# A change to a kernel

A Trainium2 kernel in raw Bass. Each change is traced through the code before it is run; then its result is given, and at the end why.

## The inputs

From the reference program:

~~~python
kernel_name = 'mk_sandwich_d1_jaxref_r4_83e46d'
_drawn_inputs = setup_inputs
def setup_inputs(seed: int=0):
    np.random.seed(seed)
    _w = jnp.asarray
    def _L0_attn_setup():
        import jax, jax.numpy as jnp
        import numpy as np
        D_MODEL = 256
        NUM_HEADS = 16
        HEAD_DIM = D_MODEL // NUM_HEADS
        key = jax.random.key(seed)
        ks = jax.random.split(key, 5)
        B, S = (1, 1024)
        scale = 0.02
        return {'x': jax.random.normal(ks[0], (B, S, D_MODEL), dtype=jnp.float32), 'w_q': jax.random.normal(ks[1], (D_MODEL, D_MODEL), dtype=jnp.float32) * scale, 'w_k': jax.random.normal(ks[2], (D_MODEL, D_MODEL), dtype=jnp.float32) * scale, 'w_v': jax.random.normal(ks[3], (D_MODEL, D_MODEL), dtype=jnp.float32) * scale, 'w_o': jax.random.normal(ks[4], (D_MODEL, D_MODEL), dtype=jnp.float32) * scale}
    _L0_attn_in = _L0_attn_setup()
    def _L0_ffn_setup():
        import jax, jax.numpy as jnp
        import numpy as np
        DIM = 256
        def _reference_tuple_inner(x, W_r, W_k, W_v, mu_r, mu_k):
            B, T, C = x.shape
            x_prev = jnp.concatenate([jnp.zeros((B, 1, C), x.dtype), x[:, :-1, :]], axis=1)
            xr = mu_r * x + (1.0 - mu_r) * x_prev
            xk = mu_k * x + (1.0 - mu_k) * x_prev
            r = jax.nn.sigmoid(jnp.einsum('btc,dc->btd', xr, W_r))
            k = jnp.einsum('btc,dc->btd', xk, W_k)
            k_act = jnp.square(jax.nn.relu(k))
            out = r * jnp.einsum('btc,dc->btd', k_act, W_v)
            new_state = x[:, -1, :]
            return (out, new_state)
        key = jax.random.key(seed)
        ks = jax.random.split(key, 6)
        B, T, C = (8, 512, DIM)
        x = jax.random.normal(ks[0], (B, T, C), dtype=jnp.float32)
        s = 1.0 / np.sqrt(C)
        W_r = jax.random.uniform(ks[1], (C, C), jnp.float32, -s, s)
        W_k = jax.random.uniform(ks[2], (C, C), jnp.float32, -s, s)
        W_v = jax.random.uniform(ks[3], (C, C), jnp.float32, -s, s)
        mu_r = jax.random.uniform(ks[4], (C,), jnp.float32)
        mu_k = jax.random.uniform(ks[5], (C,), jnp.float32)
        return {'x': x, 'W_r': W_r, 'W_k': W_k, 'W_v': W_v, 'mu_r': mu_r, 'mu_k': mu_k}
    _L0_ffn_in = _L0_ffn_setup()
    _d = {'L0_attn_x': _L0_attn_in['x'], 'L0_attn_w_q': _L0_attn_in['w_q'], 'L0_attn_w_k': _L0_attn_in['w_k'], 'L0_attn_w_v': _L0_attn_in['w_v'], 'L0_attn_w_o': _L0_attn_in['w_o'], 'L0_ffn_W_r': _L0_ffn_in['W_r'], 'L0_ffn_W_k': _L0_ffn_in['W_k'], 'L0_ffn_W_v': _L0_ffn_in['W_v'], 'L0_ffn_mu_r': _L0_ffn_in['mu_r'], 'L0_ffn_mu_k': _L0_ffn_in['mu_k']}
    _x0 = _d['L0_attn_x']
    _d['L0_attn_x'] = jax.random.normal(jax.random.fold_in(jax.random.key(seed), 1), (8, 1024, 256), dtype=_x0.dtype)
    del _x0
    return _d
def setup_inputs(seed=0):
    import zlib
    import numpy as np
    out = dict(_drawn_inputs(seed))
    spreads = {}
    factors = {}
    for name, (base, spread) in spreads.items():
        noise = np.random.default_rng([zlib.crc32(name.encode()), seed]).standard_normal(out[name].shape)
        drawn = base * np.exp(spread * noise) if base else spread * noise
        out[name] = jnp.asarray(drawn.astype(out[name].dtype))
    for name, factor in factors.items():
        out[name] = (out[name] * factor).astype(out[name].dtype)
    return out
~~~

## The kernel

This version passes the check below. Parts that the changes do not touch are left out, as marked.

~~~python
from contextlib import ExitStack
import itertools
import concourse.bass as bass
import numpy as np
from concourse import mybir
F32 = mybir.dt.float32
F32R = mybir.dt.float32r
I32 = mybir.dt.int32
ALU = mybir.AluOpType
ACT = mybir.ActivationFunctionType
AX = mybir.AxisListType
B, S, D, H = 8, 1024, 256, 16
# ... lines 13 to 18 left out
ROWS, SHIFT = 50, 48
W_NAMES = ("wq", "wk", "wv", "wo", "wkf", "wvf", "wr")
UNITS = 2 * B
STEPS = 32 * UNITS
# ... lines 23 to 37 left out
SPREAD_AT = (12, 18, 26)
FIRST_SPREADS = {1: [(1, (0,), (0,))], 2: [(1, (1,), (0,))], 5: [(1, (1,), (1,))], 6: [(2, (0,), (0,))], 7: [(2, (1,), (0,))],
                 9: [(2, (1,), (1,))], 10: [(3, (0, 1), (0,))], 11: [(3, (1,), (1,))],
                 16: [(qd, (0,), (1,)) for qd in range(4)]}
# ... lines 42 to 56 left out
def plan():
    halves = [[None, None] for _ in range(STEPS)]
# ... lines 59 to 71 left out
    for i, (u, word) in begins.items():
# ... lines 73 to 77 left out
        for row, steps in ((0, at), (1, then)):
            for part, j in enumerate(steps):
                halves[j][row] = ((word, batch), 2 if len(steps) < 2 else part)
# ... lines 81 to 84 left out
    for i in range(STEPS):
        end = []
        if halves[i][1] and halves[i][1][1]:
            end.append((halves[i][1][0], 0))
# ... lines 89 to 94 left out
    return halves, turns, ends, rests
# ... lines 96 to 153 left out
    for word, before in (("k00", "y0"), ("k10", "y1"), ("r0", "z00"), ("v0", "z01"), ("r1", "z10"), ("v1", "z11")):
# ... lines 155 to 176 left out
    def wait_ge(self, *names):
        highest = {}
        for name in names:
            sem, value = self.events.of(name)
            if sem is not None and value > highest.get(sem.name, (None, 0))[1]:
                highest[sem.name] = sem, value
        for key, (sem, value) in highest.items():
            if value > self.passed.get(key, 0):
                self.passed[key] = value
                self.engine.wait_ge(sem, value)
def sandwich_kernel(nc, x, wpack, consts, out):
    with ExitStack() as ctx:
# ... lines 189 to 209 left out
        T = [sb(f"T{i}", [128, 512]) for i in range(2)]
# ... lines 211 to 245 left out
        heads = [(b, qd, hf, kt) for b in range(B) for hf in range(2) for qd in range(4) for kt in range(8)]
# ... lines 247 to 250 left out
        def place(w):
            n = W_NAMES.index(w)
# ... lines 253 to 273 left out
        def weights_here(w):
            return "weights_in", W_NAMES.index(w) // 2
        def part_of(piece):
            def buffer(p):
                return "QK".index(p[0][0]) if p[1] else SENT.index(p[0]) % 3
            mine = [p for p in pieces if p[0][0] in "QK" and buffer(p) == buffer(piece)]
            at = mine.index(piece)
            return buffer(piece), mine[at - 1] if at else None
        def in_quad(b, qd, i, n):
            if b == qd == 0 and not (i == 0 and n == 1):
                return [("direct", i, p, n) for p in range(2)]
            return [("in_quad", b, qd, i, n)]
        def whole_of(w, c, cols=slice(0, 256)):
            at = 512 * (W_NAMES.index(w) - 3) + 256 * c
# ... lines 288 to 293 left out
        def rows_of(a):
            return slice(64 * a, 64 * a + 64) if a < 2 else slice(0, 128)
        def in_order(kind, terms):
            return sorted(terms, key=lambda one: one[1][kind in "DE"])
        def moving_of(word, n):
            kind, at = word[0], [int(d) for d in word[1:]]
            name = dict(Q="wq", K="wk", V="wv", y="wo", k="wkf", r="wr", v="wvf").get(kind)
            w = None if name is None else W_NAMES.index(name)
            src = dict(Q=xnT, K=xnT, V=xnT, D=xnT, E=xnT, y=cT, k=C, r=Bf, v=C)[kind]
            terms = list(itertools.product(range(2), TERMS))
            def operand(j, c, cols, rows):
                if src is xnT:
                    return src[j][rows, c, cols]
                return src[j][rows, c * 512 + cols.start:c * 512 + cols.stop]
            at_first = kind in "DE" or (word, n) == ("Q00", 0)
            def of(rows):
                if kind in "QKkDE":
                    mt = at[0]
                    cols = slice(0, 512) if kind == "k" else slice(at[1] * 512, at[1] * 512 + 512)
                    for k, (c, (i, j)) in enumerate(in_order(kind, terms) if at_first else terms):
                        if kind in "DE":
                            t = "DE".index(kind)
                            still = Bf[i][rows, 512 * t + 256 * c + 128 * mt:512 * t + 256 * c + 128 * mt + 128]
                        else:
                            still = (WH, WL)[i][rows, w, c, mt * 128:mt * 128 + 128]
                        yield slice(0, 512), still, operand(j, c, cols, rows), k == 0, k == 5
                else:
                    for k, (t, (c, (i, j))) in enumerate(itertools.product(range(2), terms)):
                        tokens = slice((2 * at[0] + t) * 128, (2 * at[0] + t) * 128 + 128)
                        yield (slice(t * 256, t * 256 + 256), operand(i, c, tokens, rows), (WH, WL)[j][rows, w, c, :],
                               k == 0, k % 6 == 5)
            return of
        def tensor(e):
# ... lines 327 to 363 left out
            def alone(piece):
# ... lines 365 to 372 left out
                terms = in_order(word[0], list(itertools.product(range(2), TERMS)))
# ... lines 374 to 394 left out
            def halves(enough=99.0):
# ... lines 396 to 411 left out
            def maxima(b, qd, hf, i):
# ... lines 413 to 416 left out
                with e.If(flags[0]):
# ... lines 418 to 423 left out
                    wait_all(e, in_quad(b, qd, 0, hf) + in_quad(b, qd, 1, 0) + in_quad(b, qd, 1, 1)
                             + [("rows", 0), ("rows", 1)])
                    for u in range(16):
                        a, pair, qt = u // 8, u // 4 % 2, 4 * hf + u % 4
                        rows = slice(64 * a, 64 * a + SHIFT)
                        if u >= 2:
                            e.wait_ge(top_dve, 19 * n + u - 1)
                        for kh in range(2):
                            ins = e.matmul(PS[u % 2][:, kh, :], QS[qd][rows, pair, qt * 128:qt * 128 + 128],
                                           KS[qd][rows, pair, kh * 512:kh * 512 + 512], start=True, stop=True)
# ... lines 434 to 438 left out
            def score(i, j):
                b, qd, hf, kt = heads[i]
                pair, a = j // 2, j % 2
                p.wait_ge(("rows", 0), ("rows", 1))
                if b == qd == hf == 0:
                    p.wait_ge(("flag",), in_quad(b, qd, 0, hf)[pair], in_quad(b, qd, 1, kt // 4)[pair])
                else:
                    p.wait_ge(*in_quad(b, qd, 0, hf), *in_quad(b, qd, 1, kt // 4))
                if freed[i, j]:
                    p.wait_ge(freed[i, j])
                rows = slice(64 * a, 64 * a + ROWS)
                e.matmul(PM[bank[i, j]], KS[qd][rows, pair, kt * 128:kt * 128 + 128],
                         QS[qd][rows, pair, hf * 512:hf * 512 + 512], start=True, stop=True) \
# ... lines 452 to 459 left out
            def values(i):
                b, qd, hf, kt = heads[i]
# ... lines 462 to 464 left out
                for j in range(4):
                    ins = e.matmul(PO[32 * j:32 * j + 17, :], V[b % 2][:, kt, 4 * qd + j, :], PT[i % 3][:, j, :],
                                   start=(kt == 0), stop=(kt == 7))
                ins.then_inc(*up(pe_wrote, ("values", i)))
            def period(i):
# ... lines 470 to 475 left out
                halves(.1)
# ... lines 477 to 481 left out
                halves(.55)
                if ahead:
# ... lines 484 to 486 left out
                    halves(1.25)
                    for one in ahead[1:3]:
                        score(*one)
                halves()
# ... lines 491 to 497 left out
            def tail_y_begins(g):
                piece, w = (f"y{g}", u), W_NAMES.index("wo")
# ... lines 500 to 502 left out
                for t in range(2):
                    tokens = slice((2 * g + t) * 128, (2 * g + t) * 128 + 128)
# ... lines 505 to 537 left out
            def tail_k(g):
                for mt in range(2):
                    piece = (f"k{g}{mt}", u)
                    p.wait_ge(freed[piece])
                    for c in range(2):
                        p.wait_ge(("xk", u, g, c))
                        e.matmul(PM[bank[piece]][:, 0:256],
                                 whole_of("wkf", c, slice(128 * mt, 128 * mt + 128)), group(mixes, 0, g, c),
                                 start=(c == 0), stop=(c == 1)) \
                            .then_inc(*up(pe_wrote, ("piece" if c else "k_first", piece)))
            def tail_gate(word, g):
# ... lines 549 to 554 left out
                for t in range(2):
                    for c in range(2):
                        rows = group(mixes, 1, g, c, t) if word == "r" else group(acts, 0, g, c, t)
                        m = PM[v_bank(g, t) if word == "v" else bank[piece]]
                        ins = e.matmul(m[:, 256 * t:256 * t + 256], rows, whole_of("wr" if word == "r" else "wvf", c),
# ... lines 560 to 567 left out
            warmed = itertools.count()
# ... lines 569 to 591 left out
            for i in range(PAIRED):
# ... lines 593 to 596 left out
                halves()
# ... lines 598 to 617 left out
        def scalar(e):
# ... lines 619 to 628 left out
            def parted(w):
                n = W_NAMES.index(w)
# ... lines 631 to 633 left out
            def first(word):
# ... lines 635 to 641 left out
                elif word[0] in "DE":
                    pr, n = at
                    dst, cols = (QS, KS)["DE".index(word[0])][0], slice(512 * n, 512 * n + 512)
                    for a in range(2):
                        rows = slice(64 * a, 64 * a + SHIFT)
                        e.activation(dst[rows, pr, cols], m[rows, :], ACT.Copy) \
# ... lines 648 to 669 left out
            def last_outputs(g):
                for h in range(2):
                    x_ = slice(256 * h, 256 * h + 256)
# ... lines 673 to 677 left out
            for i in range(2):
                cols = slice(512 * i, 512 * i + 512)
# ... lines 680 to 748 left out
        def vector(e):
            p = Program(e, events)
            named = itertools.count()
# ... lines 752 to 762 left out
            def ln1_means(b, g):
                cols = slice(4 * g, 4 * g + 4)
# ... lines 765 to 777 left out
            def parted(w):
                n = W_NAMES.index(w)
# ... lines 780 to 787 left out
            def top(b, qd, hf, i):
# ... lines 789 to 818 left out
            def after_T(piece, stage, head=False):
                word, b = piece
                g, c = int(word[1]), int(word[2])
                cols, m = slice(g * 512, g * 512 + 512), PM[bank[piece]]
# ... lines 823 to 835 left out
            def turned_at(piece):
                return TURNS.index(piece)
            def after_QK(piece, stage, head=False):
                (hi, lo), m, before = parts[part_of(piece)[0]], PM[bank[piece]], part_of(piece)[1]
                if not head:
                    p.wait_ge(("piece", piece))
                    if before:
                        p.wait_ge(("stored", before))
                    e.tensor_copy(hi.bitcast(F32R), m[:, :]).then_inc(*note(("hi", piece)))
                lower(lo.bitcast(F32R), m[:, :], hi, ("hi", piece), ("bank", piece), ("lo", piece))
            def after_DE(piece, stage, head=True):
                word, _ = piece
                i, pr, n = "DE".index(word[0]), int(word[1]), int(word[2])
                cols, dst, m = slice(n * 512, n * 512 + 512), (QS, KS)[i][0], PM[bank[piece]]
                if word == "E11":
                    for a in range(2):
                        rows = slice(64 * a, 64 * a + SHIFT)
                        p.wait_ge(("piece", piece))
                        e.tensor_copy(dst[rows, pr, cols], m[rows, :]).then_inc(*note(("hi", piece, a)))
                for a in range(2):
                    rows = slice(64 * a + 32 * i, 64 * a + 32 * i + 16)
                    lower(dst[rows, pr, cols], m[rows, :], dst[rows, pr, cols].bitcast(F32), ("hi", piece, 1),
# ... lines 858 to 866 left out
            def after_quad(piece, stage):
                g = piece[1]
                at, qd, u = T[g % 2], g % 4, g // 4
                odd, m = qd % 2, qd // 2
# ... lines 871 to 882 left out
                elif stage == 2:
                    cols = slice(512 * m, 512 * m + 512)
# ... lines 885 to 891 left out
            def last_quad():
                g = STEPS // 8 - 1
                at = T[g % 2]
                def turned(h):
                    x_ = slice(256 * h, 256 * h + 256)
                    p.wait_ge(("last_On", h), ("T_read", g - 2))
                    e.transpose(at[:, x_], On[:, x_]).then_inc(*note(("last_turned", h)))
                def divided(h):
                    x_, y = slice(256 * h, 256 * h + 256), slice(8 * h, 8 * h + 8)
# ... lines 901 to 916 left out
            def after_y(piece, stage):
                (word, u), g = piece, int(piece[0][1])
                hf, ts = u % 2, slice(2 * g, 2 * g + 2)
# ... lines 920 to 950 left out
            def after_z(piece, stage):
                (word, u), c = piece, int(piece[0][1])
                m = PM[bank[piece]]
                if stage == 0:
                    p.wait_ge(("piece", piece))
                    if u:
                        p.wait_ge(("product", u - 1, 1))
                    else:
                        p.wait_ge(*[("stored", (w, 0)) for w in SENT if SENT.index(w) % 3 == 2][-1:])
                    e.tensor_copy(Z[:, c, 1:513], m[:, :]).then_inc(*note(("bank", piece), ("Z", u, c)))
                    if u % 2 == 0:
                        if u:
                            p.wait_ge(("product", u - 1, 1))
# ... lines 964 to 973 left out
                elif stage < 3:
                    c, both = stage - 1, slice((stage - 1) * 512, stage * 512)
# ... lines 976 to 981 left out
                else:
                    c, both = stage - 3, slice((stage - 3) * 512, (stage - 2) * 512)
# ... lines 984 to 989 left out
            def last_mix(u):
                both = [slice(0, 512), slice(512, 1024)]
# ... lines 992 to 1007 left out
            def after_k(piece, stage):
# ... lines 1009 to 1015 left out
                for t in range(2):
                    r, cols = scratch[(1 + 4 * u + 2 + t) % 3][:, :], slice(512 * t, 512 * t + 512)
# ... lines 1018 to 1027 left out
            def after_v(piece, stage):
                (word, u), g = piece, int(piece[0][1])
                cols = slice(512 * g, 512 * g + 512)
                if stage == 0:
                    sg = Z[:, :, :].rearrange("p a b -> p (a b)")[:, g * 512:g * 512 + 512]
                    p.wait_ge(("piece", piece), ("sig", u, g), ("xk", u, 0), ("xk", u, 1))
                    e.scalar_tensor_tensor(out=A[:, cols], in0=sg, scalar=1.0, in1=PM[bank[piece]][:, :], op0=ALU.add,
                                           op1=ALU.mult).then_inc(*note(("bank", piece), ("product", u, g)))
                    norm_stats("v", u, g, lambda t: At[:, 2 * g + t, :], ("product", u, g))
# ... lines 1037 to 1048 left out
            for i in range(2):
                cols = slice(512 * i, 512 * i + 512)
# ... lines 1051 to 1084 left out
            for i in range(STEPS):
# ... lines 1086 to 1097 left out
                if hf == 1 and s in LN1_AT and b + 2 < B:
                    k = LN1_AT.index(s)
                    (ln1_stats, ln1_norm)[k % 2](b + 2, k // 2)
            u = UNITS - 1
            def tail_stats(what, g, src, *waits):
                ts = slice(2 * g, 2 * g + 2)
# ... lines 1104 to 1108 left out
            def tail_y_added(g):
                piece, ts = (f"y{g}", u), slice(2 * g, 2 * g + 2)
# ... lines 1111 to 1136 left out
            def tail_product(g, t):
                n, to = 2 * g + t, group(acts, 1, g, t)
                p.wait_ge(("piece", (f"v{g}", u)) if t else ("v_first", g), ("sig", u, g))
                e.scalar_tensor_tensor(out=to, in0=gates[:, 512 * g + 256 * t:512 * g + 256 * t + 256], scalar=1.0,
                                       in1=PM[v_bank(g, t)][:, 256 * t:256 * t + 256], op0=ALU.subtract,
                                       op1=ALU.mult).then_inc(*note(("product", u, g, t)))
                p.wait_ge(("product", u, g, t))
# ... lines 1144 to 1178 left out
        def gpsimd(e):
            p = Program(e, events)
            def rsqrt(what, u, g):
                ts = slice(2 * g, 2 * g + 2)
# ... lines 1183 to 1187 left out
            def ln1_rsqrt(b, g):
                cols = slice(4 * g, 4 * g + 4)
# ... lines 1190 to 1192 left out
            def after(piece, stage):
                word, n = piece
                if word == "quad":
                    if stage == 2:
                        u, m = n // 4, n % 4 // 2
                        cols = slice(512 * m, 512 * m + 512)
# ... lines 1199 to 1203 left out
                elif word[0] == "z" and 0 < stage < 3:
                    c = stage - 1
                    cols = slice(512 * c, 512 * c + 512)
# ... lines 1207 to 1214 left out
                elif word[0] == "v" and stage == 0:
                    rsqrt("v", n, int(word[1]))
                elif word[0] == "v":
                    g, hf = int(word[1]), n % 2
                    ts = slice(2 * g, 2 * g + 2)
                    p.wait_ge(("v", n, g, 1))
                    p.wait_ge(("off_taken", n, g))
                    e.tensor_tensor(xB[hf][:, ts, :], xB[hf][:, ts, :], At[:, ts, :], ALU.add) \
                        .then_inc(*up(pool_wrote, ("added", n, g)))
            e.memset(ones[:, :], 1.0).then_inc(*up(pool_wrote, ("ones",)))
            e.memset(half[:, :], -0.5).then_inc(*up(pool_wrote, ("half_set",)))
            for i in range(2):
                e.memset(PT[i][0:2, :, :], 1.0 - i).then_inc(*up(pool_wrote, ("line", i)))
            def lower_part(w):
                n = W_NAMES.index(w)
                hi, lo = (X[:, n, :, :].rearrange("p a b -> p (a b)") for X in (WH, WL))
                p.wait_ge(("parted_hi", w))
                e.tensor_tensor(lo, place(w), hi.bitcast(F32), ALU.subtract).then_inc(*up(pool_wrote, ("parted", w)))
            ln1_rsqrt(0, 0)
            lower_part("wv")
            ln1_rsqrt(0, 1)
            lower_part("wq")
            lower_part("wk")
            for i in range(STEPS):
                u, s = i // 32, i % 32
                b, hf = u // 2, u % 2
                for piece, stage in ENDS[i] + RESTS[i]:
                    after(piece, stage)
                if u == 0 and s in (4, 6):
                    ln1_rsqrt(1, s // 2 - 2)
                if hf == 1 and s in LN1_AT[::2] and b + 2 < B:
                    ln1_rsqrt(b + 2, LN1_AT.index(s) // 2)
            u = UNITS - 1
            def tail_rsqrt(what, g):
                ts = slice(2 * g, 2 * g + 2)
                p.wait_ge((what, "v", u, g))
                e.tensor_tensor(rsh[:, ts], veh[:, ts], half[:, 0:2], ALU.pow).then_inc(*up(pool_wrote, (what, "r", u, g)))
            def off_taken(g):
                for n in (2 * g, 2 * g + 1):
                    p.wait_ge(("xn2", u, g, 1), ("off", u, g))
                    e.tensor_scalar(xB[1][:, n, :], xB[1][:, n, :], gsm[:, n:n + 1], None, ALU.subtract) \
                        .then_inc(*up(pool_wrote, ("off_taken" if n % 2 else "off_first", u, g)))
            p.wait_ge(("whole",))
            e.tensor_scalar(whole[:, 1024:1536], whole[:, 1024:1536], 0.5, None, ALU.mult) \
                .then_inc(*up(pool_wrote, ("halved", "whole")))
            tail_rsqrt("y", 0)
            tail_rsqrt("y", 1)
            tail_rsqrt("xn2", 0)
            tail_rsqrt("xn2", 1)
            off_taken(0)
            off_taken(1)
            for g, t in itertools.product(range(2), range(2)):
                n = 2 * g + t
                p.wait_ge(("v", "v", u, g, t))
                e.tensor_tensor(rsh[:, n:n + 1], veh[:, n:n + 1], half[:, 0:1], ALU.pow) \
                    .then_inc(*up(pool_wrote, ("v", "r", u, g, t)))
        def sync(e):
            p = Program(e, events)
            flags = []
            lately = {0: [], 1: []}
            named = itertools.count()
            def load_xa(b):
                for g in range(0 if b else 1, 2):
                    if b:
                        p.wait_ge(("piece", ("T11", b - 1)))
                    e.dma_start(xA[:, 4 * g:4 * g + 4, :],
                                x[b, g * 512:g * 512 + 512, :].rearrange("(t p) c -> p t c", p=128)) \
                        .then_inc(*up(xa_in[g], ("xA", b, g), by=16))
            def load_xb(u):
                b, hf = u // 2, u % 2
                p.wait_ge(("out", u - 2) if u >= 2 else ("parted", "wvf"))
                e.dma_start(xB[hf][:, :, :], x[b, hf * 512:hf * 512 + 512, :].rearrange("(t p) c -> p t c", p=128)) \
                    .then_inc(*up(xb_in[hf], ("xB", u), by=16))
            def store(piece):
                word, b = piece
                i, mt, n = "QK".index(word[0]), int(word[1]), int(word[2])
                u = part_of(piece)[0]
                for j in range(2):
                    p.wait_ge((("hi", "lo")[j], piece), *(lately[mt] if b else ()))
                    e.dma_start(scr[i, 8 * mt:8 * mt + 8, i ^ j ^ 1, :, n * 512:n * 512 + 512], parts[u][j]) \
                        .then_inc(*up(part_stored[u], *([("stored", piece)] if j else [("stored_hi", piece)]), by=16))
            def spread(b, qd, tensors=(0, 1), halves=(0, 1), counter=None):
                counter = counter or quad_in[qd]
                cols = slice(512 * halves[0], 512 * halves[-1] + 512)
                for i in tensors:
                    dst, runs = ((QS, Q_RUNS), (KS, K_RUNS))[i]
                    for a, (slot, j, n) in itertools.product(range(2), runs):
                        p.wait_ge(*[("stored", (f"{'QK'[i]}{qd // 2}{h}", b)) for h in halves], ("rows", 1))
                        if b:
                            p.wait_ge(("values", 64 * (b - 1) + 32 + 8 * qd + 7))
                        name = next(named)
                        e.dma_start(
                            dst[qd][64 * a + 16 * slot:64 * a + 16 * (slot + n), :, cols].bitcast(F32),
                            scr[i, 4 * qd + a:4 * qd + 4:2, j:j + n, :, cols].rearrange("h j r n -> (j r) h n")) \
                            .then_inc(*up(counter, ("spread", name), by=16))
                up(counter, ("spread_all", name), *[("in_quad", b, qd, i, n) for i in tensors for n in halves], by=0)
                lately[qd // 2] = (lately[qd // 2] + [("spread_all", name)])[-2:]
            def top(qd, hf, i):
                n = i // 8
                if not flags:
                    p.wait_ge(("flag",))
                    flags.append(e.value_load(flag[0:1, 0:1], min_val=0, max_val=1))
                with e.If(flags[0]):
                    e.wait_ge(top_dve, 19 * n + 19)
                    wait_all(e, [("rows", 0), ("rows", 1)])
                    for a, pair, t in itertools.product(range(2), range(2), range(2)):
                        at, row = 64 * a + SHIFT + t, 8 * a + 4 * pair
                        e.dma_start(QS[qd][at:at + 1, pair, 512 * hf:512 * hf + 512].bitcast(F32)
                                    .rearrange("a (q n) -> a q n", n=128), (top_hi, top_lo)[t][row:row + 4, :]).then_inc(top_sp, 16)
            first = list(first_in)
            e.dma_start(xA[:, 0:2, :], x[0, 0:256, :].rearrange("(t p) c -> p t c", p=128)) \
                .then_inc(*up(xa_in[0], ("xA", 0, 0), by=16))
            e.dma_start(ident[:, :], consts[:, 0:128]).then_inc(*up(ident_in, ("ident",), by=16))
            e.dma_start(wide, wpack[:, 3588:4612]).then_inc(*up(wide_in, ("wide_in",), by=16))
            load_xa(0)
            e.dma_start(mask[:, :], consts[:, 128:256]).then_inc(*up(consts_in, ("mask",), by=16))
            e.dma_start(mu[:, :], wpack[:, 3584:3588]).then_inc(*up(consts_in, ("consts",), by=16))
            e.dma_start(xb_flat[0], wpack[:, 1024:2048]).then_inc(*up(weights_in[1], ("weights_in", 1), by=16))
            e.dma_start(xb_flat[1], wpack[:, 2048:3072]).then_inc(*up(weights_in[2], ("weights_in", 2), by=16))
            e.dma_start(T[0][:, :], wpack[:, 3072:3584]).then_inc(*up(weights_in[3], ("weights_in", 3), by=16))
            for qd, i, a in itertools.product(range(4), range(2), range(2)):
                p.wait_ge(("line", 0), ("line", 1))
                e.dma_start((KS, QS)[i][qd][64 * a + SHIFT:64 * a + SHIFT + 2, :, :].bitcast(F32)
                            .rearrange("s p n -> s (p n)"), PT[i][0:2, :, :].rearrange("s j n -> s (j n)")) \
                    .then_inc(*up(rows_in if qd else rows0_in, ("row", qd, i, a), by=16))
            up(rows0_in, ("rows", 0), by=0)
            up(rows_in, ("rows", 1), by=0)
            load_xa(1)
            top(0, 0, 0)
            store(("Q00", 0))
            for i in range(STEPS):
                u, s = i // 32, i % 32
                b, hf = u // 2, u % 2
                if i % 8 == 7 and i + 1 < STEPS:
                    top(heads[i + 1][1], heads[i + 1][2], i + 1)
                if s == 12:
                    load_xb(u)
                for (word, n), stage in ENDS[i]:
                    if word[0] in "QK":
                        store((word, n))
                for (word, n), stage in RESTS[i]:
                    if word == "v1" and stage == 1:
                        p.wait_ge(("added", n, 0), ("added", n, 1))
                        e.dma_start(out[n // 2, n % 2 * 512:n % 2 * 512 + 512, :].rearrange("(t p) c -> p t c", p=128),
                                    xB[n % 2][:, :, :]).then_inc(*up(out_stored[n % 2], ("out", n), by=16))
                if i == STEPS - 16:
                    p.wait_ge(("piece", ("T11", B - 1)))
                    e.dma_start(whole, wpack[:, 1536:3584]).then_inc(*up(whole_in, ("whole",), by=16))
                if u == 0:
                    for work in FIRST_SPREADS.get(s, ()):
                        spread(0, *work, first.pop())
                if b + 2 < B and (hf, s) == (0, 20):
                    load_xa(b + 2)
                if b + 1 < B and hf == 1 and s in SPREAD_AT:
                    spread(b + 1, SPREAD_AT.index(s))
                if b + 1 < B and hf == 1 and s == 31:
                    spread(b + 1, 3)
            u = UNITS - 1
            for n in range(4):
                p.wait_ge(("added", u, n // 2, n % 2))
                e.dma_start(out[B - 1, 512 + n * 128:512 + n * 128 + 128, :], xB[1][:, n, :]) \
                    .then_inc(*up(out_stored[1], ("out", u, n), by=16))
            for w in range(3):
                p.wait_ge(("stored", [q for q in pieces if q[0][0] in "QK" and part_of(q)[0] == w][-1]))
            p.wait_ge(("out", u - 1), ("out", u, 3))
        for engine in (tensor, scalar, vector, gpsimd, sync):
            engine(Blank())
        events.counting, events.values = False, {}
        program = ctx.enter_context(nc.Block())
        program.sync(sync)
        program.gpsimd(gpsimd)
        program.scalar(scalar)
        program.vector(vector)
        program.tensor(tensor)
def kernel(**inputs):
    import numpy as _np
    import concourse.bacc as _bacc
    from concourse import mybir as _mybir
    from concourse.bass_utils import run_bass_kernel_spmd as _run
    def rows(a, order=_np.arange(256)):
        return _np.ascontiguousarray(_np.asarray(a).T[order].reshape(2, 128, 256).transpose(1, 0, 2)).reshape(128, 512)
    names = ["L0_attn_w_q", "L0_attn_w_k", "L0_attn_w_v", "L0_attn_w_o", "L0_ffn_W_k", "L0_ffn_W_v",
             "L0_ffn_W_r"]
    mus = [_np.asarray(inputs[n]).reshape(2, 128).T for n in ("L0_ffn_mu_r", "L0_ffn_mu_k")]
    turned = _np.arange(256).reshape(2, 2, 4, 16).transpose(0, 2, 1, 3).reshape(256)
    packed = [rows(inputs[n], turned) if n == "L0_attn_w_o" else rows(inputs[n]) for n in names]
    p = _np.arange(128)
    heads = (p[:64].reshape(4, 1, 16) + _np.zeros((1, 4, 1), int)).reshape(256)
    wide = [w.reshape(128, 2, 256)[:, :, heads].reshape(128, 512) for w in packed[0:2]]
    wpack = _np.ascontiguousarray(_np.concatenate(packed + mus + wide, axis=1))
    consts = _np.concatenate([(p[:, None] == p[None, :]), (p[:, None] // 16 == p[None, :] // 16)],
                             axis=1).astype(_np.float32)
    arrays = {"x_dram": _np.ascontiguousarray(inputs["L0_attn_x"]), "w_dram": wpack, "c_dram": consts}
    nc = _bacc.Bacc("TRN2", target_bir_lowering=False, num_devices=1, dynamic_dma_scratch_size=256)
    args = [nc.dram_tensor(n, a.shape, _mybir.dt.from_np(a.dtype), kind="ExternalInput").ap()
            for n, a in arrays.items()]
    args.append(nc.dram_tensor("out_dram", (B, S, D), _mybir.dt.float32, kind="ExternalOutput").ap())
    sandwich_kernel(nc, *args)
    r = _run(nc, [arrays], core_ids=[0])
    return _np.asarray(r.results[0]["out_dram"])
~~~

## The check

Each version is built for the chip and then run in the instruction-level simulator with its race detector on. The run must end, and the outputs must be finite and agree with the reference within bounds. A version can fail by a data race, a semaphore race, a deadlock, NaN or inf, wrong values, a read of memory that it has not written, or a refusal by the build. The simulator fills memory that was never written with NaN and refuses most reads of bytes that still belong to an earlier tile. The race detector takes semaphore waits and drains, with what follows from them, as order. Queue order serves between TensorE's matmuls and transposes, except in the row-tile case below; on another engine it does not order a compute instruction's write after an earlier compute instruction's read, whatever the distance. It also counts as data races, when nothing orders them, two engines on one PSUM bank and 32-partition quadrant, reads included; two matmuls from different row tiles of one tiling mode into one bank and quadrant; and two Pool instructions in which different Q7 cores both read or both write the same 16 partitions, the cores being counted from each operand's start partition. A wait on an engine's compute instruction covers its earlier compute instructions. Most reads of SBUF or PSUM bytes last written under another tensor's name are refused, padding included.

## Change 1, to the kernel above

~~~diff
--- before.py
+++ after.py
@@ -1308,7 +1308,7 @@
                             scr[i, 4 * qd + a:4 * qd + 4:2, j:j + n, :, cols].rearrange("h j r n -> (j r) h n")) \
                             .then_inc(*up(counter, ("spread", name), by=16))
                 up(counter, ("spread_all", name), *[("in_quad", b, qd, i, n) for i in tensors for n in halves], by=0)
-                lately[qd // 2] = (lately[qd // 2] + [("spread_all", name)])[-2:]
+                lately[qd // 2] = (lately[qd // 2] + [("spread_all", name)])[-4:]
             def top(qd, hf, i):
                 n = i // 8
                 if not flags:
@@ -1366,9 +1366,11 @@
                 if b + 2 < B and (hf, s) == (0, 20):
                     load_xa(b + 2)
                 if b + 1 < B and hf == 1 and s in SPREAD_AT:
-                    spread(b + 1, SPREAD_AT.index(s))
+                    for n in range(2):
+                        spread(b + 1, SPREAD_AT.index(s), halves=(n,))
                 if b + 1 < B and hf == 1 and s == 31:
-                    spread(b + 1, 3)
+                    for n in range(2):
+                        spread(b + 1, 3, halves=(n,))
             u = UNITS - 1
             for n in range(4):
                 p.wait_ge(("added", u, n // 2, n % 2))
~~~

### Trace

1. Hunk 1: `lately[qd // 2]` keeps four `("spread_all", name)` entries instead of two. Hunk 2: for batches 1 to 7, the spreads of quads 0 to 2 (`SPREAD_AT`, s = 12, 18, 26) and of quad 3 (s = 31) become two calls each, `halves=(0,)` then `halves=(1,)`. Touched: `QS[qd]`, `KS[qd]`, `scr`, semaphore `quad_in[qd]`, the names `in_quad` and `spread_all`, and the number of DMAs on the sync queue.

2. Shapes. `cols = slice(512 * halves[0], 512 * halves[-1] + 512)` gives 0:512 for n = 0 and 512:1024 for n = 1. Destination and source use the same `cols`, and together the calls cover 0:1024. Batch 0 already passes one-half lists such as `(1, (0,), (0,))`, so the form is a legal one. No bytes are lost or written twice.

3. Loop variable. Does the `n` of the new loop disturb anything? Inside `spread`, `n` is local. In `sync`, `n` is used as a comprehension or loop target each time (`for (word, n), stage in ENDS[i]`, `for n in range(4)`), so it is rebound before use. Closed.

4. Waits before the DMAs. The half 0 call waits for `("stored", (Q or K, qd // 2, 0))`, the half 1 call for its own half. Both wait for `("values", 64 * (b - 1) + 32 + 8 * qd + 7)`, the last read of this quad by the previous batch, since the values of a head step follow its scores. So writing over `QS`/`KS` stays ordered after the old reads. Each half of `scr` is read only after its own store. Closed.

5. `lately`. `store` for mt must wait for all earlier spreads reading that part of `scr`. Quads 2·mt and 2·mt+1 now make two entries each, four in all, and `[-4:]` keeps them all. `wait_ge` reduces to the highest value per semaphore, so the wait is for the second half's total on each of the two `quad_in` semaphores. For the first batch, `lately` holds entries of batch 0's spreads as well; the last four for mt = 0 at the time of batch 2's stores are the four of batch 1. Batch 1's stores see only batch 0's entries: quad 0 is not in `FIRST_SPREADS`, quad 1 adds five (s = 1, 2, 5 and one at 16) counting all, of which four at most are kept; keeping more than two can only add waits. No fault found here.

6. Semaphore values. `counter = counter or quad_in[qd]`: the new calls pass no counter, so both halves raise the same `quad_in[qd]`. Let R be the number of DMAs per half call, and V the total before. The half 0 call ends with `up(counter, ..., ("in_quad", b, qd, i, 0), by=0)` at V + 16R; half 1 ends at V + 32R. Formerly all four names stood for the one final total, which only the whole set could reach.

7. Question: who waits for the intermediate V + 16R? `score(i, j)` for b ≥ 1 does `p.wait_ge(*in_quad(b, qd, 0, hf), *in_quad(b, qd, 1, kt // 4))`. With hf = 0 and kt = 0, both names are half 0, so the tensor engine waits for V + 16R. The first wait for half 1 comes at kt = 4.

8. Does anything order the half 1 DMAs after half 0 has landed, or after that wait? Between the calls the sync engine waits only for `("stored", ...)`, `("rows", 1)` and `("values", ...)`, none of which concerns the half 0 DMAs. Both sets are in flight at once. The Trainium skill's DMA page says that DMAs on one engine or queue do not finish in order, and that two DMAs sharing a semaphore let a wait pass on the later one's early increments. So V + 16R can be reached with part of half 0 missing and part of half 1 landed.

9. Could the tensor engine have already learned of completion elsewhere? `maxima` waits for both K halves, but inside `e.If(flags[0])`. The `store` that waits for `lately` belongs to a later batch, and the sync engine's knowledge would reach `score` too late. Quad 3, issued at s = 31, is in the same position. Batch 0 avoids the situation: each of its partial spreads takes its own `first.pop()` counter.

10. Remaining: the middle trip (batch 4) and last (batch 7) repeat the pattern. A data race on `KS`/`QS` half 0 follows from the same wait, as a consequence. No cycle arises: the two calls stand where the one stood and wait for nothing that it did not, the longer `lately` adds only waits for DMAs issued earlier, and the tensor engine waits for no more than before.

11. Forecast: the intermediate wait on `quad_in[0]` at batch 1 can be met by increments of either half, on every schedule the order permits. A semaphore race is expected first; the data race on the same operands is second.

Verdict before the run: it fails with a semaphore race (chance of passing: 4 in 100).

### Result

The version failed with a semaphore race.

~~~text
SemaphoreRace: PE (I-13677) waits for semaphore $118 quad_in0 >= 128, which can be met by SP (I-317) (incremented it to 16), SP (I-318) (incremented it to 32), SP (I-319) (incremented it to 48), SP (I-320) (incremented it to 64), SP (I-322) (incremented it to 80), SP (I-323) (incremented it to 96), SP (I-324) (incremented it to 112), SP (I-325) (incremented it to 128) and also by SP (I-327) (incremented it to 144), SP (I-328) (incremented it to 160), SP (I-329) (incremented it to 176), SP (I-330) (incremented it to 192), SP (I-332) (incremented it to 208), SP (I-333) (incremented it to 224), SP (I-334) (incremented it to 240), SP (I-335) (incremented it to 256): on hardware the wait may pass after either.
~~~

## Trying a fix

Steps 6 to 8 found it: the eight half 0 DMAs I-317 to I-325 raise `quad_in0` to 128, which PE I-13677 awaits, while I-327 to I-335 take it to 256 unordered. Half 1 needs its own counter: `first_in[-9 - qd]`, whose batch 0 wait precedes `values(39 + 8 * qd)`.

~~~diff
--- before.py
+++ after.py
@@ -1295,5 +1295,5 @@
                         .then_inc(*up(part_stored[u], *([("stored", piece)] if j else [("stored_hi", piece)]), by=16))
             def spread(b, qd, tensors=(0, 1), halves=(0, 1), counter=None):
-                counter = counter or quad_in[qd]
+                counter = counter or (first_in[-9 - qd] if halves == (1,) else quad_in[qd])
                 cols = slice(512 * halves[0], 512 * halves[-1] + 512)
                 for i in tensors:
~~~

Each wait then counts every increment issued on its semaphore so far, and the next batch's increments follow PE's `values`, after that wait. `FIRST_SPREADS` pops eight counters before s = 16, so index -9 - qd is the counter of that same quad's Q half 1, already awaited by its scores. The four entries of `lately` now name four semaphores. The risk is the left-out definition of `first_in`, likely a list of twelve semaphores, and the left-out helpers. Chance of passing: 88 in 100.

The patched version passed the check.

The pass confirms that a counter for half 1 removes the semaphore race; the patched version was not run on a chip. It cures the fault: half 0 can still be awaited by itself, both halves may stay in flight, and nothing of the change is given up. The forecast's twelve semaphores in `first_in` are a guess at a left-out line; the printed code pops twelve, so it holds at least that many, and the index counts from the end as `pop` does. The `[-4:]` of `lately` was not tested alone.

## Why change 1 failed

The deciding rule comes from the message, and the Trainium skill's DMA page agrees: two DMAs in flight on one semaphore can pass a wait before the earlier one has landed. Before the change each quad's `in_quad` names for batches 1 to 7 stood at the final total, which needs every DMA. A chip would be harmed: scores could read half 0 of `QS`/`KS` before it had landed.

The trace in hindsight. Step 8, on steps 6 and 7, decided it, with R = 8 and V = 0. Step 5 holds false words. "quad 0 is not in `FIRST_SPREADS`" is wrong, since the entry at 16 covers `range(4)`. "quad 1 adds five (s = 1, 2, 5 and one at 16)" is wrong: those are four, and the other entry added to `lately[0]` is quad 0's. Neither touches the verdict. The result settles that the intermediate total is refused while both halves share a semaphore. The data race named second was not run apart; in the patched version the wait for half 0 counts half 0's DMAs alone, so its cause is gone.

To carry over. When one batch of DMAs on a semaphore is split so that a reader waits on an intermediate total, check that the later DMAs are issued only after that total is reached, or count them on another semaphore. If that semaphore was used before, check that the new increments are ordered after its earlier waits, or after the increments that those waits counted.
